# A change to a kernel

A Trainium2 kernel in raw Bass. Each change is traced through the code before it is run; then its result is given, and at the end why.

## The inputs

The reference program's inputs, by name, type and shape:

~~~text
L0_attn_x: float32 [16, 512, 256]
L0_attn_c_attn_w: float32 [768, 256]
L0_attn_c_attn_b: float32 [768]
L0_attn_q2l_w: float32 [32, 16]
L0_attn_q2l_b: float32 [32]
L0_attn_kv2l_w: float32 [32, 16]
L0_attn_kv2l_b: float32 [32]
L0_attn_l2o_w: float32 [16, 32]
L0_attn_l2o_b: float32 [16]
L0_attn_wqk_w: float32 [32, 32]
L0_attn_wqk_b: float32 [32]
L0_attn_cproj_w: float32 [256, 256]
L0_attn_cproj_b: float32 [256]
L0_ffn_wg: float32 [64, 256]
L0_ffn_shared_w1: float32 [1536, 256]
L0_ffn_shared_w2: float32 [256, 768]
L0_ffn_expert_w1: float32 [64, 1536, 256]
L0_ffn_expert_w2: float32 [64, 256, 768]
~~~

## The kernel

This version passes the check below. Parts that the changes do not touch are left out, as marked.

~~~python
from contextlib import ExitStack
import numpy as np
import concourse.bass as bass
from concourse import mybir
ALU = mybir.AluOpType
ACT = mybir.ActivationFunctionType
AX = mybir.AxisListType
F32 = mybir.dt.float32
BF16 = mybir.dt.bfloat16
I32 = mybir.dt.int32
P = 128
BATCH, SEQ, C = 16, 512, 256
TOK = BATCH * SEQ
CC = C // P
E, TOPK, CAP, F = 64, 8, 160, 768
FC = F // P
BLK = 512
TPB = BLK // P
NBLK = TOK // BLK
NT = TOK // P
ROW = C + E
GRP = 4
NG = E // GRP
TAIL = CAP - P
NH, HD, L = 16, 16, 32
EPS = 1e-5
FLT_EPS = float(np.finfo(np.float32).eps)
def need(eng, sem, value):
    if isinstance(value, int) and value <= 0:
        return
    eng.wait_ge(sem, value)
# ... lines 32 to 56 left out
class Blk:
# ... lines 58 to 60 left out
    def plus(self, k):
        return Blk(self.pair, self.odd + k)
def pairs_loop(nc, eng, n_blocks, body, steps=None):
    body(Blk(0, 0), 2)
    start = steps.n if steps else 0
    body(Blk(0, 1), 2)
    per = 2 * (steps.n - start) if steps else 0
    turns = n_blocks // 2 - 2
    with eng.Fori(1, 1 + turns) as pair:
        if steps:
            steps.loop(pair - 1, per)
        body(Blk(pair, 0), 2)
        body(Blk(pair, 1), 2)
    if steps:
        steps.end_loop(turns)
    body(Blk(n_blocks // 2 - 1, 0), 1)
    body(Blk(n_blocks // 2 - 1, 1), 0)
def token_major(dram, i):
    return dram[bass.ds(i * BLK, BLK), :].rearrange("(t p) n -> p t n", p=P)
def ffn_dense(nc, tag, src, acc, xtab, cumtab, cend_dram, a):
    with ExitStack() as ctx:
        def sb(name, shape, dt=F32):
            return ctx.enter_context(nc.sbuf_tensor(f"{tag}_{name}", shape, dt))
        def sem(name):
            return nc.alloc_semaphore(f"{tag}_{name}")
        ident = sb("ident", [P, P])
        tri_f = sb("tri_f", [P, TPB, BLK])
        tri = sb("tri", [P, TPB, BLK], BF16)
# ... lines 89 to 94 left out
        xT = [sb(f"xT{b}", [P, CC, BLK]) for b in range(2)]
        hT = [sb(f"hT{b}", [P, FC, BLK]) for b in range(2)]
        silu = [sb(f"silu{b}", [P, BLK]) for b in range(2)]
        xout = [sb(f"xout{b}", [P, TPB, C]) for b in range(2)]
        gates_out = [sb(f"gates_out{b}", [P, TPB, E]) for b in range(2)]
        cum_sb = [sb(f"cum{b}", [E, BLK]) for b in range(2)]
# ... lines 101 to 125 left out
        def bank(name):
            return ctx.enter_context(nc.psum_tensor(f"{tag}_{name}", [P, 512], F32))
# ... lines 128 to 159 left out
        with nc.Block() as block:
            @block.sync
            def _(sp):
# ... lines 163 to 186 left out
                def turn(b, more):
                    need(sp, out_ready, 2 * (b.i - 1))
                    sp.dma_start(xres[b.odd][:], token_major(src, b.i)).then_inc(xres_in[b.odd], 16)
                    if more >= 2:
                        load_x(b.plus(2))
                        keep_xln(b.plus(2))
                    if more >= 1:
                        keep_route(b.plus(1))
# ... lines 195 to 202 left out
            def _(pool):
# ... lines 204 to 206 left out
            def _(pe):
# ... lines 208 to 216 left out
                def logits(b):
                    pe.wait_ge(xT_ready, b.i + 1)
                    for t in range(TPB):
                        for c in range(CC):
                            last = pe.matmul(side[0][:, t * E:(t + 1) * E], xT[b.odd][:, c, t * P:(t + 1) * P],
                                             wg_sb[:, c, :], start=(c == 0), stop=(c == CC - 1))
                    last.then_inc(logits_ready, 1)
                def ranks(b):
                    pe.wait_ge(route_ready, b.i + 1)
                    for t in range(TPB):
                        last = pe.matmul(side[1][0:E, t * P:BLK], mask[:, t, :], tri[:, t, t * P:BLK],
                                         start=(t == 0), stop=(t == TPB - 1), skip_group_check=True)
                    last.then_inc(cum_ready, 1)
                def up(b, f):
                    need(pe, h_ready, b.i * FC + f - 1)
                    for half, dst in ((0, up1[f % 2]), (1, up2[f % 2])):
                        for c in range(CC):
                            o = half * F + f * P
                            last = pe.matmul(dst[:], w1[:, c, o:o + P], xT[b.odd][:, c, :],
# ... lines 236 to 254 left out
                def turn(b, more):
                    if more:
                        turn_x(b.plus(1))
                    up(b, 0)
                    if more:
                        logits(b.plus(1))
                    for f in range(1, FC):
                        up(b, f)
                    if more:
                        ranks(b.plus(1))
# ... lines 265 to 267 left out
            def _(act):
# ... lines 269 to 271 left out
                def out_xT(b):
                    act.wait_ge(turned, b.i + 1)
                    act.activation(xT[b.odd][:, 0, :], side[0][:], ACT.Copy)
                    act.activation(xT[b.odd][:, 1, :], side[1][:], ACT.Copy).then_inc(xT_ready, 1)
# ... lines 276 to 286 left out
                def turn(b, more):
                    if more:
                        out_xT(b.plus(1))
                    silus(b, 0)
                    silus(b, 1)
                    if more:
                        exps(b.plus(1))
                    if more >= 2:
                        std_of(b.plus(2))
# ... lines 296 to 299 left out
            def _(dve):
# ... lines 301 to 361 left out
                def cum_out(b):
# ... lines 363 to 367 left out
                    st.step(dve.tensor_copy(carry[:], cum_sb[b.odd][:, BLK - 1:BLK]))
                    dve.tensor_copy(cend[:, bass.ds(b.i * TPB, TPB)],
                                    cum_sb[b.odd][:, P - 1:BLK:P]).then_inc(cum_read, 1)
# ... lines 371 to 392 left out
                def turn(b, more):
                    if more >= 2:
                        ln_stats(b.plus(2))
                    product(b, 0)
                    if more:
                        route_a(b.plus(1))
                    product(b, 1)
                    if more:
                        route_b(b.plus(1))
                    product(b, 2)
                    if more:
                        route_c(b.plus(1))
                    product(b, 3)
                    product(b, 4)
                    if more >= 2:
                        ln_apply(b.plus(2))
                    product(b, 5)
                    if more:
                        cum_out(b.plus(1))
                    out_sum(b)
                pairs_loop(nc, dve, NBLK, turn, st)
def ffn_routed(nc, tag, acc, xtab, cumtab, cend_dram, a):
# ... lines 415 to 417 left out
    with ExitStack() as ctx:
        def sb(name, shape, dt=F32):
            return ctx.enter_context(nc.sbuf_tensor(f"{tag}_{name}", shape, dt))
        def sem(name):
            return nc.alloc_semaphore(f"{tag}_{name}")
        def bank(name):
            return ctx.enter_context(nc.psum_tensor(f"{tag}_{name}", [P, 512], F32))
# ... lines 425 to 446 left out
        xT = sb("xT", [P, CC, GRP, CAP])
# ... lines 448 to 482 left out
        def groups_loop(eng, body, steps=None):
            start = steps.n if steps else 0
            body(0, 2)
            per = steps.n - start if steps else 0
            with eng.Fori(1, NG - 2) as g:
                if steps:
                    steps.loop(g - 1, per)
                body(g, 2)
            if steps:
                steps.end_loop(NG - 3)
            body(NG - 2, 1)
            body(NG - 1, 0)
        with nc.Block() as block:
            @block.sync
            def _(sp):
# ... lines 498 to 512 left out
            def _(pool):
# ... lines 514 to 558 left out
            def _(pe):
# ... lines 560 to 573 left out
                def up(g, k, s):
# ... lines 575 to 580 left out
                    for half, dst in ((0, up1[s]), (1, up2[s])):
                        for j in range(HF):
                            o = half * F + (s * HF + j) * P
                            for c in range(CC):
                                last = pe.matmul(dst[:, j * CAP:(j + 1) * CAP], w1[k][:, c, o:o + P],
                                                 xT[:, c, k, :], start=(c == 0), stop=(c == CC - 1))
# ... lines 587 to 623 left out
            def _(act):
                def out_xT(g):
                    act.wait_ge(turned, 2 * g + 1)
                    for c in range(CC):
                        last = act.activation(xT[:, c, :, 0:P], turn_x[c][:].rearrange("p (k n) -> p k n", k=GRP),
                                              ACT.Copy)
                    last.then_inc(xT_ready, 1)
                def out_xT_tail(g):
                    act.wait_ge(turned, 2 * g + 2)
                    for c in range(CC):
                        last = act.activation(xT[:, c, :, P:CAP],
# ... lines 635 to 664 left out
            def _(dve):
# ... lines 666 to 714 left out
                            st.step(last)
                    last.then_inc(wy_ready, 1)
                def product(g, k, s):
                    x = g * GRP + k
                    dve.wait_ge(silu_ready, 2 * x + s + 1)
                    need(dve, down_ready, x - 1)
                    dve.tensor_tensor(hT[k % 2][:, s * HF:(s + 1) * HF, :],
                                      up1[s][:, 0:HF * CAP].rearrange("p (f n) -> p f n", f=HF),
                                      silu[s][:].rearrange("p (f n) -> p f n", f=HF), ALU.mult).then_inc(h_ready, 1)
                def weigh(g, k):
                    x = g * GRP + k
                    dve.wait_ge(back_ready, x + 1)
                    if k == 0:
                        dve.wait_ge(wy_ready, g + 1)
                    need(dve, y_added, 32 * (x - GRP + 1))
                    st.step(dve.tensor_scalar(y[:, k, :], back[:, 0:C], wy[:, k:k + 1], None, ALU.mult))
                    dve.tensor_scalar(yt[:, k, :], back[0:TAIL, C:2 * C], wyt[:, k:k + 1], None, ALU.mult)\
                       .then_inc(y_ready, 1)
                dve.wait_ge(const_in, 16 * N_CONST)
                tiles_of(0)
                tokens_of(0)
                x_indices(0)
                y_indices(0)
                tiles_of(1)
                tokens_of(1)
                gate_weights(0)
                def turn(g, more):
                    if more >= 1:
                        x_indices(g + 1)
                    product(g, 0, 0)
                    if more >= 2:
                        tiles_of(g + 2)
                    product(g, 0, 1)
                    for k in range(1, GRP):
                        product(g, k, 0)
                        product(g, k, 1)
                        weigh(g, k - 1)
                        if k == 2 and more >= 2:
                            tokens_of(g + 2)
                    weigh(g, GRP - 1)
                    if more >= 1:
                        y_indices(g + 1)
                        gate_weights(g + 1)
                groups_loop(dve, turn, st)
HC = NH // 4
STACK = 3 * L
SHIFT = STACK + 2
# ... lines 762 to 769 stand in the diff
         [("latq", 0), ("latq_s", 0), ("latk", 0), ("latk_s", 0)],
         [("qk", 0), ("latq", 1), ("latq_s", 1), ("max", 12)],
         [("latk", 1), ("latk_s", 1), ("max", 13)],
         [("qk", 1), ("latq", 2), ("latq_s", 2), ("max", 14)],
         [("latk", 2), ("latk_s", 2), ("max", 15)],
         [("qk", 2), ("max", 0), ("max", 1)],
         [("max", 2), ("max", 3)],
         [("max", 4)],
         [("max", 5)],
         [("max", 6), ("max", 7)],
# ... lines 780 to 785 stand in the diff
    scale = float(np.float32(L ** -0.5))
    FR = mybir.dt.float32r
    with ExitStack() as ctx:
        def sb(name, shape, dt=F32):
            return ctx.enter_context(nc.sbuf_tensor(f"{tag}_{name}", shape, dt))
        def sem(name):
            return nc.alloc_semaphore(f"{tag}_{name}")
        def bank(name):
            return ctx.enter_context(nc.psum_tensor(f"{tag}_{name}", [P, 512], F32))
        ident = sb("ident", [P, P])
        ident_b = sb("ident_b", [P, P], BF16)
        masks_f = sb("masks_f", [P, 2, P])
        masks = sb("masks", [P, 2, P], BF16)
        wqk_in = sb("wqk_in", [P, CC, 2 * C])
        latq_w = sb("latq_w", [P, 2, 2, P])
        latk_w = sb("latk_w", [P, 2, 2, P])
        qk_w = sb("qk_w", [P, P])
        cols = sb("cols", [P, 9])
        cos = sb("cos", [P, BLK])
        sin = sb("sin", [P, BLK])
        kv8 = sb("kv8", [L, P])
        l2o8 = sb("l2o8", [L, P])
        bmask = sb("bmask", [P, P])
        wv = sb("wv", [P, 2, C])
        bv = sb("bv", [P, 2])
        kvb = sb("kvb", [L, 1])
        l2ob = sb("l2ob", [P, C])
        at8 = sb("at8", [P, P])
        wvp = sb("wvp", [P, CC, C])
        bvb = sb("bvb", [P, 2, P])
        kvbb = sb("kvbb", [L, P])
        vbias = sb("vbias", [P, C])
        wp = sb("wp", [P, CC, C])
        pbias = sb("pbias", [P, C])
        xin = sb("xin", [P, TPB, C])
        xres = sb("xres", [P, TPB, C])
        xln = sb("xln", [P, TPB, C])
        xT = sb("xT", [P, CC, BLK])
        qT = sb("qT", [P, CC, BLK])
        kT = sb("kT", [P, CC, BLK])
        rot1 = sb("rot1", [P, BLK])
        rot2 = sb("rot2", [P, BLK])
        rotq = sb("rotq", [P, BLK])
        rotk = sb("rotk", [P, BLK])
        K_HI, K_LO, Q_HI, Q_LO = range(4)
        parts = [sb(f"parts{b}", [P, 4, BLK], FR) for b in range(2)]
        stacks = sb("stacks", [SHIFT, NH - 4, 2, BLK], FR)
        stacks3 = [sb(f"stacks3_{b}", [SHIFT, 4, 2, BLK], FR) for b in range(2)]
        v = sb("v", [P, TPB, NH, L])
        negmax = sb("negmax", [P, TPB, NH])
        m_hi = sb("m_hi", [NH, BLK], FR)
        m_lo = sb("m_lo", [NH, BLK], FR)
        PW = BLK + (BLK - P) + (BLK - 2 * P) + P
        PO = [0, BLK, BLK + BLK - P, PW - P]
        prob = [sb(f"prob{b}", [P, PW]) for b in range(2)]
        o_sb = sb("o", [P, HC, BLK])
        orec = sb("orec", [P, TPB, 4])
        ytok = sb("ytok", [P, TPB, C])
        yT = sb("yT", [P, CC, BLK])
# ... lines 845 to 848 left out
        std = sb("std", [P, TPB])
        rstd = sb("rstd", [P, TPB])
        newton = sb("newton", [P, TPB])
        unused = sb("unused", [P, 1])
        work = [bank(f"work{b}") for b in range(2)]
        smax = [bank(f"smax{b}") for b in range(2)]
        score = [bank(f"score{b}") for b in range(3)]
        obank = bank("obank")
        const_in = sem("const_in")
        set_up = sem("set_up")
        set_mm = sem("set_mm")
        x_in = sem("x_in")
        xres_in = sem("xres_in")
        stack_in = [sem(f"stack_in{c}") for c in range(HC)]
        shift_in = sem("shift_in")
        out_kept = sem("out_kept")
        vec = sem("vec")
        var_ready = sem("var_ready")
        std_ready = sem("std_ready")
        ln_ready = sem("ln_ready")
        front_ready = sem("front_ready")
        front_act = sem("front_act")
        front_dve = sem("front_dve")
        back_ready = sem("back_ready")
        back_act = sem("back_act")
        back_dve = sem("back_dve")
        split_ready = sem("split_ready")
        rotq_ready = sem("rotq_ready")
        smax_ready = sem("smax_ready")
        smax_read = sem("smax_read")
        neg_ready = sem("neg_ready")
        m_ready = sem("m_ready")
        score_ready = sem("score_ready")
        exp_ready = sem("exp_ready")
        pv_ready = sem("pv_ready")
        o_out = sem("o_out")
        xres_ready = sem("xres_ready")
        N_CONST = 17
        items = [x for slot in SLOTS for x in slot if x[0] != "max"]
        front = [x for x in items if x not in BACK]
        assert len(items) % 2 == 0 and [x for x in items if x in BACK] == BACK
        assert items[-2:] == front[-2:] and not any(name in BY_SCALAR for name, _ in items[-2:])
        NFA, NFD = read_before(front, len(front), True), read_before(front, len(front), False)
        NBA, NBD = read_before(BACK, len(BACK), True), read_before(BACK, len(BACK), False)
        def slot_items(k, with_front, with_back):
            return [x for x in SLOTS[k] if x[0] != "max" and (with_back if x in BACK else with_front)]
        def slot_heads(k):
            return [h for name, h in SLOTS[k] if name == "max"]
        def bank_of(item):
            return work[items.index(item) % 2]
        def wait_ready(eng, i, item):
            if item in BACK:
                eng.wait_ge(back_ready, len(BACK) * i + BACK.index(item) + 1)
            else:
                eng.wait_ge(front_ready, len(front) * i + front.index(item) + 1)
        def taken_by(item):
            scalar = item[0] in BY_SCALAR
            if item in BACK:
                return (back_act, NBA, read_before(BACK, BACK.index(item) + 1, True)) if scalar else \
                       (back_dve, NBD, read_before(BACK, BACK.index(item) + 1, False))
            return (front_act, NFA, read_before(front, front.index(item) + 1, True)) if scalar else \
                   (front_dve, NFD, read_before(front, front.index(item) + 1, False))
        def wait_taken(eng, i, item):
            s, per, place = taken_by(item)
            eng.wait_ge(s, per * i + place)
        max_order = [h for slot in SLOTS for name, h in slot if name == "max"]
        MAX_AT = {h: n for n, h in enumerate(max_order)}
        def stacked(b, h):
            return stacks[:, h, :, :] if h < NH - 4 else stacks3[b.odd][:, h - (NH - 4), :, :]
        def turns_of(c):
            at = CHUNKS.index(c)
            return at % 2, CHUNKS[at - 2]
        with nc.Block() as block:
            @block.sync
            def _(sp):
                n = 0
                for dst_, s in ((ident, a["ident"]), (masks_f, a["masks"]), (wqk_in, a["wqkin"]),
                                (latq_w, a["latq"]), (latk_w, a["latk"]), (qk_w, a["qkw"]), (cols, a["cols"]),
                                (cos, a["cos"]), (sin, a["sin"]), (kv8, a["kv8"]), (l2o8, a["l2o8"]),
                                (bmask, a["bmask"]), (wv, a["wv"]), (bv, a["bv"]), (kvb, a["kvb"]),
                                (wp, a["wp"])):
                    sp.dma_start(dst_[:], s).then_inc(const_in, 16)
                    n += 1
                sp.dma_start(l2ob[:], a["l2ob"].unsqueeze(0).to_broadcast([P, C])).then_inc(const_in, 16)
                sp.dma_start(pbias[:], a["pbias"].unsqueeze(0).to_broadcast([P, C])).then_inc(const_in, 16)
                assert n + 2 == N_CONST + 1
                def load_x(i):
                    need(sp, ln_ready, i)
                    sp.dma_start(xin[:], token_major(src, i)).then_inc(x_in, 16)
                def stack(b, c):
                    own, _ = turns_of(c)
                    sp.wait_ge(split_ready, HC * b.i + CHUNKS.index(c) + 1)
                    need(sp, score_ready, 3 * (NH * (b.i - (2 if c == 3 else 1)) + 4 * c + 4))
                    for h in range(4):
                        rows = slice(L * h, L * (h + 1))
                        for r, (k_part, q_part) in enumerate(((K_HI, Q_HI), (K_LO, Q_HI), (K_HI, Q_LO))):
                            sp.dma_start(stacked(b, 4 * c + h)[L * r:L * (r + 1), :, :].bitcast(F32),
                                         parts[own][rows, k_part:q_part + 1:q_part - k_part, :].bitcast(F32))\
                                .then_inc(stack_in[c], 16)
                def shift(b):
                    sp.wait_ge(m_ready, b.i + 1)
                    for r, part in ((STACK, m_hi), (STACK + 1, m_lo)):
                        sp.dma_start(stacks[r:r + 1, :, 1, :].bitcast(F32), part[0:NH - 4, :].bitcast(F32))\
                            .then_inc(shift_in, 16)
                        sp.dma_start(stacks3[b.odd][r:r + 1, :, 1, :].bitcast(F32), part[NH - 4:NH, :].bitcast(F32))\
                            .then_inc(shift_in, 16)
                def keep_out(i):
                    sp.wait_ge(back_dve, NBD * (i + 1))
                    sp.dma_start(token_major(dst, i), xout[:]).then_inc(out_kept, 16)
                load_x(0)
                load_x(1)
                for c in CHUNKS:
                    stack(Blk(0, 0), c)
                shift(Blk(0, 0))
                def turn(b, more):
                    i = b.i
                    if more >= 2:
                        load_x(i + 2)
                    if more:
                        stack(b.plus(1), CHUNKS[0])
                    if not isinstance(i, int) or i > 0:
                        keep_out(i - 1)
                    sp.dma_start(xres[:], token_major(src, i)).then_inc(xres_in, 16)
                    if more:
                        for c in CHUNKS[1:]:
                            stack(b.plus(1), c)
                        shift(b.plus(1))
                pairs_loop(nc, sp, BATCH, turn)
                keep_out(BATCH - 1)
                sp.wait_ge(out_kept, 16 * BATCH)
            @block.tensor
            def _(pe):
                def to_bank(i, item, with_front, with_back):
                    turn_i = i + 1 if item in BACK else i - 1
                    at = items.index(item)
                    before = [x for x in items[at % 2:at:2] if (with_back if x in BACK else with_front)]
                    if before:
                        x = before[-1]
                        wait_taken(pe, turn_i + (-1 if x in BACK else 1), x)
                    else:
                        need(pe, front_dve, NFD * (turn_i + 1))
                    return bank_of(item)
                def front_item(i, item, with_back):
                    name, c = item
                    if name == "xT" and c == 0:
                        pe.wait_ge(ln_ready, i + 1)
                    if (name, c) == ("q", 0):
                        wait_taken(pe, i, ("xT", CC - 1))
                    if (name, c) == ("latq", CHUNKS[0]):
                        wait_taken(pe, i, ("q", CC - 1))
                    if (name, c) == ("latk", CHUNKS[0]):
                        wait_taken(pe, i, ("k", CC - 1))
                    if name == "qk":
                        pe.wait_ge(rotq_ready, HC * i + CHUNKS.index(c) + 1)
                    w = to_bank(i, item, True, with_back)
                    if name == "xT":
                        for t in range(TPB):
                            last = pe.transpose(w[:, t * P:(t + 1) * P], xln[:, t, c * P:(c + 1) * P], ident[:])
                    elif name in ("q", "k"):
                        o = (C if name == "k" else 0) + c * P
                        for h in range(CC):
                            last = pe.matmul(w[:], wqk_in[:, h, o:o + P], xT[:, h, :],
                                             start=(h == 0), stop=(h == CC - 1))
                    elif name == "v":
                        for t in range(2):
                            tok = (2 * c + t) * P
                            for h in range(CC):
                                last = pe.matmul(w[:, t * C:(t + 1) * C], xT[:, h, tok:tok + P], wvp[:, h, :],
                                                 start=(h == 0), stop=(h == CC - 1))
                    elif name == "qk":
                        last = pe.matmul(w[:], qk_w[:], rotq[:], start=True, stop=True)
                    else:
                        lw, x = (latq_w, qT) if "q" in name[3:4] else (latk_w, kT)
                        last = pe.matmul(w[:], lw[:, c % 2, int(name.endswith("_s")), :], x[:, c // 2, :],
                                         start=True, stop=True)
                    last.then_inc(front_ready, 1)
                def max_tile(b, h, t):
                    if h % 4 == 0 and t == 0:
                        pe.wait_ge(stack_in[h // 4], 16 * 12 * (b.i + 1))
                    if h == 4 * CHUNKS[0] and t == 0:
                        need(pe, m_ready, b.i)
                    n = TPB * (NH * b.i + MAX_AT[h]) + t
                    need(pe, smax_read, n - 1)
                    s, st_ = smax[t % 2], stacked(b, h)
                    pe.matmul(s[:, 0:(t + 1) * P], st_[0:STACK, 1, t * P:(t + 1) * P],
                              st_[0:STACK, 0, 0:(t + 1) * P], start=True, stop=False)
                    pe.matmul(s[:, t * P:(t + 1) * P], ident_b[:], masks[:, 0, :], start=False, stop=True)\
                      .then_inc(smax_ready, 1)
                def turn_maxima(i):
                    pe.wait_ge(smax_read, TPB * NH * (i + 1))
# ... lines 1039 to 1058 stand in the diff
                        pe.wait_ge(exp_ready, 3 * x + kt + 1)
                    if kt == 0:
                        if h == 0:
                            wait_taken(pe, i, ("v", 1))
                            need(pe, o_out, HC * i)
                        elif h % 4 == 0:
                            pe.wait_ge(o_out, HC * i + h // 4)
                    q = L * (h % 4)
                    last = pe.matmul(obank[q:q + L, kt * P:BLK], v[:, kt, h, :],
                                     prob[h % 2][:, PO[kt]:PO[kt] + BLK - kt * P],
                                     start=(kt == 0), stop=(kt == TPB - 1))
                    if kt == TPB - 1:
                        last.then_inc(pv_ready, 1)
                def back_item(i, item, w):
                    name, c = item
                    if name == "o":
                        pe.wait_ge(o_out, HC * i + c + 1)
                        for t in range(TPB):
                            last = pe.transpose(w[:, t * P:(t + 1) * P], o_sb[:, c, t * P:(t + 1) * P], ident[:])
                    elif name == "yT":
                        if c == 0:
                            wait_taken(pe, i, ("o", HC - 1))
                        for t in range(TPB):
                            last = pe.transpose(w[:, t * P:(t + 1) * P], ytok[:, t, c * P:(c + 1) * P], ident[:])
                    else:
                        if c == 0:
                            wait_taken(pe, i, ("yT", CC - 1))
                        for t in range(2):
                            tok = (2 * c + t) * P
                            for h in range(CC):
                                last = pe.matmul(w[:, t * C:(t + 1) * C], yT[:, h, tok:tok + P], wp[:, h, :],
                                                 start=(h == 0), stop=(h == CC - 1))
                    last.then_inc(back_ready, 1)
                pe.wait_ge(const_in, 16 * (N_CONST + 1))
                pe.matmul(work[0][:, 0:P], kv8[:], l2o8[:], start=True, stop=True).then_inc(set_mm, 1)
                pe.wait_ge(set_up, 1)
                for h in range(CC):
                    for g in range(2):
                        pe.matmul(work[1][:, h * C + g * P:h * C + (g + 1) * P], wv[:, g, h * P:(h + 1) * P],
                                  at8[:], start=True, stop=True)
                for g in range(2):
                    pe.matmul(score[0][:, g * P:(g + 1) * P], bvb[:, g, :], at8[:], start=True, stop=False)
                    last = pe.matmul(score[0][:, g * P:(g + 1) * P], kvbb[:], l2o8[:], start=False, stop=True)
                last.then_inc(set_mm, 1)
                pe.wait_ge(set_up, 2)
                for k in range(len(SLOTS)):
                    for item in slot_items(k, True, False):
                        front_item(0, item, False)
                    for h in slot_heads(k):
                        for t in range(TPB):
                            max_tile(Blk(0, 0), h, t)
                turn_maxima(0)
# ... lines 1111 to 1138 stand in the diff
                    if n >= 2:
                        wait_taken(pe, BATCH - 1, BACK[n - 2])
                    back_item(BATCH - 1, item, bank_of(item))
            @block.scalar
            def _(act):
                def std_of(i):
                    act.wait_ge(var_ready, i + 1)
                    act.activation(std[:], varp[:], ACT.Sqrt).then_inc(std_ready, 1)
                def take(i, item):
                    name, c = item
                    if name not in BY_SCALAR:
                        return
                    wait_ready(act, i, item)
                    w = bank_of(item)
                    if name == "xT":
                        act.activation(xT[:, c, :], w[:], ACT.Copy).then_inc(front_act, 1)
                    elif name == "q":
                        act.activation(qT[:, c, :], w[:], ACT.Identity, bias=cols[:, c:c + 1]).then_inc(front_act, 1)
                    elif name == "k":
                        act.activation(kT[:, c, :], w[:], ACT.Identity, bias=cols[:, 2 + c:3 + c])\
                           .then_inc(front_act, 1)
                    else:
                        act.activation(yT[:, c, :], w[:], ACT.Copy).then_inc(back_act, 1)
                def exps(i, h):
                    x = NH * i + h
                    need(act, pv_ready, x - 1)
                    for j, width in ((0, BLK), (1, BLK - P), (2, BLK - P)):
                        act.wait_ge(score_ready, 3 * x + j + 1)
                        act.activation(prob[h % 2][:, PO[j]:PO[j] + width], score[j][:, 0:width], ACT.Exp,
                                       scale=scale).then_inc(exp_ready, 1)
                def o_take(i, c):
                    act.wait_ge(pv_ready, NH * i + 4 * c + 4)
                    if c == 0:
                        need(act, back_ready, len(BACK) * (i - 1) + HC)
                    act.activation(o_sb[:, c, :], obank[:], ACT.Copy).then_inc(o_out, 1)
                act.wait_ge(const_in, 16 * (N_CONST + 1))
                std_of(0)
                std_of(1)
                for item in front:
                    take(0, item)
                def turn(b, more):
                    i = b.i
                    def banked(k):
                        for item in slot_items(k, more > 0, not isinstance(i, int) or i > 0):
                            take(i - 1 if item in BACK else i + 1, item)
                    banked(0)
                    for h in range(NH):
                        exps(i, h)
                        banked(h + 1)
                        if h % 4 == 1 and h > 4:
                            o_take(i, h // 4 - 1)
                        if h == 11 and more >= 2:
                            std_of(i + 2)
                    o_take(i, HC - 1)
                    banked(NH + 1)
                pairs_loop(nc, act, BATCH, turn)
                for item in BACK:
                    take(BATCH - 1, item)
            @block.gpsimd
            def _(pool):
# ... lines 1199 to 1203 left out
                pairs_loop(nc, pool, BATCH, turn)
            @block.vector
            def _(dve):
# ... lines 1207 to 1227 left out
                def take(i, item):
# ... lines 1229 to 1233 left out
                    if name == "v":
                        if c == 0:
                            need(dve, pv_ready, NH * i)
                        for t in range(2):
                            last = dve.tensor_tensor(v[:, 2 * c + t, :, 0:HD],
                                                     w[:, t * C:(t + 1) * C].rearrange("p (h d) -> p h d", h=NH),
                                                     vbias[:].rearrange("p (h d) -> p h d", h=NH), ALU.add)
# ... lines 1241 to 1243 left out
                    elif name == "o":
# ... lines 1245 to 1251 left out
                    elif name == "proj":
# ... lines 1253 to 1257 left out
                    elif name == "qk":
                        bias = cols[:, 8:9]
                        own, before = turns_of(c)
                        p_ = parts[own]
                        need(dve, stack_in[before], 16 * 12 * (i + (CHUNKS.index(c) >= 2)))
# ... lines 1263 to 1269 left out
                    else:
# ... lines 1271 to 1275 left out
                        else:
# ... lines 1277 to 1279 left out
                            if is_q:
                                dve.tensor_tensor(rotq[:], rot1[:], rot2[:], ALU.add).then_inc(rotq_ready, 1)
                                dve.wait_ge(rotq_ready, HC * i + CHUNKS.index(c) + 1)
                            else:
                                need(dve, split_ready, HC * i + CHUNKS.index(c))
                                st.step(dve.tensor_tensor(rotk[:], rot1[:], rot2[:], ALU.add))
                            st.settle()
                def maxima(i, h):
                    for t in range(TPB):
                        n = TPB * (NH * i + MAX_AT[h]) + t
# ... lines 1290 to 1294 left out
                def split_maxima(i):
                    dve.wait_ge(neg_ready, i + 1)
                    need(dve, shift_in, 64 * i)
                    st.step(dve.tensor_copy(m_hi[:], smax[0][0:NH, :]))
                    st.settle()
                    dve.tensor_tensor(m_lo[:], smax[0][0:NH, :], m_hi[:].bitcast(F32), ALU.subtract)\
                       .then_inc(m_ready, 1)
                dve.wait_ge(const_in, 16 * (N_CONST + 1))
                st.step(dve.tensor_copy(ident_b[:], ident[:]))
                st.step(dve.tensor_copy(masks[:], masks_f[:]))
# ... lines 1305 to 1320 left out
                dve.tensor_tensor(vbias[:], score[0][:, 0:C], l2ob[:], ALU.add).then_inc(set_up, 1)
# ... lines 1322 to 1325 left out
                for k in range(len(SLOTS)):
                    for item in slot_items(k, True, False):
                        take(0, item)
                    for h in slot_heads(k):
# ... lines 1330 to 1332 left out
                def turn(b, more):
                    i = b.i
                    for k in range(len(SLOTS)):
                        if k == len(SLOTS) - 1 and more:
                            split_maxima(i + 1)
                        for item in slot_items(k, more > 0, not isinstance(i, int) or i > 0):
                            take(i - 1 if item in BACK else i + 1, item)
                        if more:
                            for h in slot_heads(k):
# ... lines 1342 to 1346 left out
                pairs_loop(nc, dve, BATCH, turn, st)
                for item in BACK:
                    take(BATCH - 1, item)
def program(nc, a):
# ... lines 1351 to 1359 left out
    attention(nc, "at", x1, x2, a)
    ffn_dense(nc, "d2", x2, a["out"], xtab, cumtab, cend, a)
    ffn_routed(nc, "r2", a["out"], xtab, cumtab, cend, a)
def laid_out(v):
    f = {k: np.asarray(x) for k, x in v.items()}
# ... lines 1365 to 1375 left out
    tri = np.zeros((P, TPB, BLK), np.float32)
    for t in range(TPB):
        tri[:, t, :] = np.arange(BLK)[None, :] >= t * P + part[:, None]
# ... lines 1379 to 1411 left out
    m["l2ob"] = np.tile(f["L0_attn_l2o_b"], NH)
# ... lines 1413 to 1415 left out
    m["masks"] = np.stack([hidden, hidden.T], 1).astype(np.float32)
    return {k: np.ascontiguousarray(x) for k, x in m.items()}
def kernel(**inputs):
# ... lines 1419 to 1422 left out
    args = {k: nc.dram_tensor(f"in_{k}", x.shape, F32, kind="ExternalInput").ap() for k, x in arrays.items()}
    args["out"] = nc.dram_tensor("out_0", (TOK + P, C), F32, kind="ExternalOutput").ap()
    program(nc, args)
    r = run_bass_kernel_spmd(nc, [{f"in_{k}": x for k, x in arrays.items()}], core_ids=[0])
    return r.results[0]["out_0"][0:TOK].reshape(BATCH, SEQ, C)
~~~

## The check

Each version is built for the chip and then run in the instruction-level simulator with its race detector on. The run must end, and the outputs must be finite and agree with the reference within bounds. A version can fail by a data race, a semaphore race, a deadlock, NaN or inf, wrong values, a read of memory that it has not written, or a refusal by the build. The simulator fills memory that was never written with NaN and refuses most reads of bytes that still belong to an earlier tile.

## Change 1, to the kernel above

~~~diff
--- before.py
+++ after.py
@@ -762,8 +762,8 @@
 CHUNKS = (3, 0, 1, 2)
 BACK = [("o", c) for c in range(HC)] + [("yT", c) for c in range(CC)] + [("proj", u) for u in range(2)]
 BY_SCALAR = ("xT", "q", "k", "yT")
-SLOTS = [[("o", 0), ("o", 1), ("xT", 0), ("xT", 1)],
-         [("q", 0), ("q", 1), ("o", 2), ("o", 3)],
+SLOTS = [[("o", 0), ("xT", 0), ("o", 1), ("xT", 1)],
+         [("o", 2), ("q", 0), ("o", 3), ("q", 1)],
          [("k", 0), ("k", 1), ("latq", 3), ("latq_s", 3)],
          [("latk", 3), ("latk_s", 3), ("yT", 0), ("yT", 1)],
          [("qk", 3), ("proj", 0), ("proj", 1)],
@@ -780,6 +780,10 @@
          [("max", 8), ("max", 9)],
          [("max", 10), ("max", 11)],
          [("v", 0), ("v", 1)]]
+def mixed(n_own, n_taken):
+    steps = [((n + 1.0) / n_own, True, n) for n in range(n_own)]
+    steps += [((n + 0.9) / n_taken, False, n) for n in range(n_taken)]
+    return [(own, n) for _, own, n in sorted(steps)]
 def read_before(items, n, scalar):
     return sum((name in BY_SCALAR) == scalar for name, _ in items[:n])
 def attention(nc, tag, src, dst, a):
@@ -1039,20 +1043,19 @@
                     for t in range(TPB):
                         last = pe.transpose(smax[0][0:NH, t * P:(t + 1) * P], negmax[:, t, :], ident[:])
                     last.then_inc(neg_ready, 1)
-                def scores(b, h):
+                def scores(b, h, kt):
                     x = NH * b.i + h
-                    if h == 0:
+                    if h == 0 and kt == 0:
                         pe.wait_ge(shift_in, 64 * (b.i + 1))
                     st_ = stacked(b, h)
-                    for kt in range(TPB):
-                        s, o = (score[kt], 0) if kt < 3 else (score[2], BLK - 2 * P)
-                        if kt < 3:
-                            need(pe, exp_ready, 3 * (x - 1) + kt + 1)
-                        pe.matmul(s[:, o:o + BLK - kt * P], st_[:, 0, kt * P:(kt + 1) * P], st_[:, 1, kt * P:BLK],
-                                  start=True, stop=False)
-                        last = pe.matmul(s[:, o:o + P], ident_b[:], masks[:, 1, :], start=False, stop=True)
-                        if kt != 2:
-                            last.then_inc(score_ready, 1)
+                    s, o = (score[kt], 0) if kt < 3 else (score[2], BLK - 2 * P)
+                    if kt < 3:
+                        need(pe, exp_ready, 3 * (x - 1) + kt + 1)
+                    pe.matmul(s[:, o:o + BLK - kt * P], st_[:, 0, kt * P:(kt + 1) * P], st_[:, 1, kt * P:BLK],
+                              start=True, stop=False)
+                    last = pe.matmul(s[:, o:o + P], ident_b[:], masks[:, 1, :], start=False, stop=True)
+                    if kt != 2:
+                        last.then_inc(score_ready, 1)
                 def weighted(i, h, kt):
                     x = NH * i + h
                     if kt < 3:
@@ -1111,28 +1114,35 @@
                 def turn(b, more):
                     i = b.i
                     with_front, with_back = more > 0, not isinstance(i, int) or i > 0
-                    def banked(k):
-                        for item in slot_items(k, with_front, with_back):
-                            if item in BACK:
-                                back_item(i - 1, item, to_bank(i - 1, item, with_front, with_back))
+                    def banked(item):
+                        if item in BACK:
+                            back_item(i - 1, item, to_bank(i - 1, item, with_front, with_back))
+                        else:
+                            front_item(i + 1, item, with_back)
+                    for item in slot_items(0, with_front, with_back):
+                        banked(item)
+                    for h in range(NH):
+                        here = slot_items(h + 1, with_front, with_back)
+                        tiles = [(m, t) for m in slot_heads(h + 1) if more for t in range(TPB)]
+                        early = TPB if not here and len(tiles) == 2 * TPB else 0
+                        for own, n in mixed(TPB, early):
+                            if own:
+                                scores(b, h, n)
                             else:
-                                front_item(i + 1, item, with_back)
-                    banked(0)
-                    for h in range(NH):
-                        scores(b, h)
-                        banked(h + 1)
-                        tiles = [(m, t) for m in slot_heads(h + 1) for t in range(TPB)] if more else []
-                        per = len(tiles) // TPB
-                        for kt in range(TPB):
-                            for m, t in tiles[kt * per:(kt + 1) * per]:
-                                max_tile(b.plus(1), m, t)
-                            if h:
-                                weighted(i, h - 1, kt)
+                                max_tile(b.plus(1), *tiles[n])
+                        for own, n in mixed(TPB if h else 0, len(here) + len(tiles) - early):
+                            if own:
+                                weighted(i, h - 1, n)
+                            elif n < len(here):
+                                banked(here[n])
+                            else:
+                                max_tile(b.plus(1), *tiles[n - len(here) + early])
                     if more:
                         turn_maxima(i + 1)
                     for kt in range(TPB):
                         weighted(i, NH - 1, kt)
-                    banked(NH + 1)
+                    for item in slot_items(NH + 1, with_front, with_back):
+                        banked(item)
                 pairs_loop(nc, pe, BATCH, turn)
                 wait_taken(pe, BATCH - 2, BACK[-1])
                 for n, item in enumerate(BACK):
~~~

### Trace

1. Hunks in order.
- `SLOTS` rows 0 and 1 are reordered. This moves item positions in `items`, and so the `work[0]`/`work[1]` choice in `bank_of`.
- `mixed` is new: a build-time interleaving of two counts.
- `scores` takes `kt` and issues one tile per call (`score[0..2]`, `shift_in`, `exp_ready`, `score_ready`).
- The PE `turn` places maximum tiles (`smax`) among scores, and banked items (`work`) among `weighted` calls (`obank`). The PE tail after `pairs_loop` is only context.

2. Positions in `items`. New: o0 0, xT0 1, o1 2, xT1 3, o2 4, q0 5, o3 6, q1 7, k0 8, k1 9, latq3 10, latq_s3 11, latk3 12, latk_s3 13, yT0 14, yT1 15, qk3 16, proj0 17, proj1 18. `bank_of` gives `work[items.index(item) % 2]`. All four o items are now in `work[0]`; xT0, xT1, q0 and q1 are all in `work[1]`. The old order had o0 at 0, o1 at 1, o2 at 6 and o3 at 7, so the o items alternated 0, 1, 0, 1.

3. Do the asserts still hold? The BACK subsequence is o0..o3, yT0, yT1, proj0, proj1, equal to `BACK`. The item count is unchanged, and the last two items are v0 and v1, both in `front` and not in `BY_SCALAR`. Front order is still xT0, xT1, q0, q1, k0, so the `read_before` counts stand.

4. Does the steady turn protect the shared banks? `to_bank` builds `items[at % 2:at:2]`, filtered by what runs. For o1 (at 2) it finds o0 and waits for its taking by DVE; for o2, o1; for xT1 (at 3), xT0 through `front_act`. For xT0 (at 1) the list is empty, and `need(pe, front_dve, NFD * (turn_i + 1))` covers v0 and v1 of the earlier block. In turn 0 without back items, k0 finds no predecessor and falls to the same wait. In the last turn yT1 finds no front predecessor and does likewise. The prologue goes through `front_item`, hence `to_bank`: xT0, xT1, q0, q1 chain in `work[1]`. These places close.

5. Does `mixed` issue each tile once? `mixed(4, 0)` yields own 0 to 3 and an empty second list, so nothing is divided by zero. `mixed(4, 4)` yields keys 0.225, 0.25, 0.475, 0.5 and so on: other, own, alternately, each in rising n. For h=10 slot 11 has heads 2 and 3 and no item, so `early` is 4: tiles 0 to 3 go among the scores, and the second loop uses `tiles[n - 0 + 4]`, tiles 4 to 7. For h=9, slot 10 has qk2 and eight tiles; `early` is 0 and `tiles[n - 1 + 0]` starts at 0. In the last turn tiles are empty. Coverage is exact.

6. Scores. `shift_in` is waited on at `h == 0 and kt == 0`, before the first stacked read with the shift rows. Three increments of `score_ready` per head remain, kt 2 being skipped and kt 3 closing `score[2]`. Maximum tiles between them write `smax`, a different bank, so no accumulation group in `score` is disturbed. The same holds for `work` writes between the `obank` tiles of `weighted`.

7. Could the new PE order deadlock? At h=1, PE issues scores(1), then k0 before weighted(0,0). ACT runs exps(1), needing `pv_ready` 16i only, and then takes k0 and k1. latq3 waits for k0's taking, whose producers have all been issued. At h=2, exps(2) needs `pv_ready` 16i+1, supplied by weighted(0,3) in the previous iteration; yT0 needs o3 taken by DVE, which precedes it in DVE's slots. At h=9, weighted(8,0) waits for `o_out` 4i+2; ACT gives it after exps(9), whose scores PE has already issued. The early tiles of head 8 at h=14 wait for `stack_in[2]`; that stack waits for the scores of head 11, issued three heads before. No cycle shows.

8. The PE tail, after the last turn:
`wait_taken(pe, BATCH - 2, BACK[-1])`, then per n: `if n >= 2: wait_taken(pe, BATCH - 1, BACK[n - 2])` and `back_item(BATCH - 1, item, bank_of(item))`.
This does not use `to_bank`. It orders item n only behind the taking of item n-2, which fits banks that alternate along BACK. Does it fit the new banks?
n=0: o0 writes `work[0]` after `o_out` reaches 4·15+1 = 61.
n=1: o1 writes `work[0]` too. Its only wait is `pe.wait_ge(o_out, HC * i + c + 1)` = 62, which ACT met at o_take(15,1), earlier than this tail. There is no wait on `back_dve`.

9. Who reads the o0 result? "o" is not in `BY_SCALAR`, so DVE takes it from `bank_of(("o", 0))` = `work[0]`, after `wait_ready` sees `back_ready` 8·15+1 = 121. That value arrives with the last transpose of o0. PE meanwhile goes straight to the transposes of o1 on the same bank and partitions. No semaphore links DVE's read of o0 to PE's write of o1. The Trainium skill's PSUM page says that a TensorE write and a VectorE access to one bank and quadrant at once raise `PSUM_COLLISION`, the hardware not arbitrating. DVE's internal arithmetic in that take is left out, but it has to read these columns to consume the item.

10. Does some other wait cover it? `back_ready` is incremented by PE itself, and the BATCH-2 wait covers the previous block only. At n=2, o2 waits for o0 taken, yet o1 sits in the same bank unread; at n=3, o3 waits for o1 taken while o2 is unread. yT0 (bank 0) waits for o3 via `wait_taken(pe, i, ("o", HC - 1))`, so it is safe. yT1 and proj0 share bank 1, and proj0 waits for yT1 taken. The hole is o1, o2 and o3.

11. Weighing. The loop body, prologue and new interleaving close. The unordered pairs in the tail exist on every schedule, since no edge joins them. If the run went on, block 15 could also take wrong values, but the race detector should meet the unordered bank access first. The forecast is a data race on `work[0]` between the transposes of o1 and DVE's reading of o0 for the last block.

Verdict before the run: it fails with a data race (chance of passing: 3 in 100).

### Result

The version failed with a data race.

~~~text
PsumBankConflict: PSUM bank conflict (core 0): DVE READ(at_work0) and the earlier PE WRITE(at_work0) both use PSUM bank 0, partitions 0-31, and nothing orders them: the earlier instruction is PE instruction #10193 and engine DVE is only synchronized with PE instructions through #10189.
Prior Instruction I-8868 :  PE Matmult out=[dt.float32@at_work0_set+384:[[512, 128], [1, 128]]] in=[dt.float32@at_ident_set:[[128, 128], [1, 128]], dt.float32@at_o_set+896:[[2048, 128], [1, 128]]] start_tensor_calc=True stop_tensor_calc=True is_transpose=True tile_size=(128, 128) tile_position=(0, 0)  update:S[at_back_ready]++1
Current Instruction I-12589 : DVE Reciprocal wait:S[at_back_dve]>=90 out=[dt.float32@at_orec_set:[[16, 128], [1, 16]]] in=[dt.float32@at_work0_set+16:[[512, 128], [32, 16]]]  update:S[at_vec]++1
~~~

## Trying a fix

Steps 8 and 9 found it. PE #10193 is o1's last transpose (`at_o_set+896` is 512 + 3·128) into `at_work0`; DVE's Reciprocal reads o0 there, synchronized only through #10189. The tail needs each item's wait on its bank's previous user, not on `BACK[n - 2]`.

~~~diff
--- before.py
+++ after.py
@@ -1147,6 +1147,7 @@
                 wait_taken(pe, BATCH - 2, BACK[-1])
                 for n, item in enumerate(BACK):
-                    if n >= 2:
-                        wait_taken(pe, BATCH - 1, BACK[n - 2])
+                    before = [x for x in BACK[:n] if bank_of(x) is bank_of(item)]
+                    if before:
+                        wait_taken(pe, BATCH - 1, before[-1])
                     back_item(BATCH - 1, item, bank_of(item))
             @block.scalar
~~~

Now o1, o2 and o3 each wait for the o item before them, yT0 for o3, proj0 for yT1 and proj1 for yT0. Items o0 and yT1 are first in their banks; the wait for the last item of block 14 covers them. Every awaited take follows a result already issued, so no deadlock appears, and no semaphore count changes. The remaining risk is a fault in left-out DVE lines or later in the tail, which the stop would have hidden; it looks small. Chance of passing: 94 in 100.

The patched version passed the check.

The pass confirms that the tail's missing order was the fault, and the patch cures it; the patched version was not run on a chip. Each added wait names the last user of the same bank, so no order beyond need comes in. What it gives up is overlap in the tail: the transposes of o1, o2 and o3 cannot run while DVE still takes the item before. Both `SLOTS` rows and the interleaving stay.

## Why change 1 failed

The deciding rule is the message's: two engines on one PSUM bank and the same partitions need an order between them. The Trainium skill's PSUM page measures such overlaps as `PSUM_COLLISION` with wrong reads, and o1 can also overwrite o0 unread. Before the change, o0 to o3 stood at 0, 1, 6 and 7 in `items` and alternated banks, so a wait for the item two back was a wait for the bank's last user. A chip would be exposed to harm (not run).

The trace in hindsight. The forecast of the trace was right. Step 8 decided it: it set the tail's `BACK[n - 2]` wait beside the new banks. Steps 9 and 10 named the reader and the missing edge. Step 9 rested on DVE lines left out when it said that the take "has to read these columns"; the message supplies that read. The pairs o1 with o2 and o2 with o3, also named in step 10, are not in the message; the patched version orders both. Its pass also supports steps 5 to 7, since the new interleaving stands in it unchanged.

To carry over. When a change reorders a list whose positions select PSUM banks, check each place, in the loop or outside it, that waits by a fixed distance, such as `BACK[n - 2]`. Recompute for each item there which earlier item last used its bank.
